# A change to a kernel

A Trainium2 kernel in raw Bass. Each change is traced through the code before it is run; then its result is given, and at the end why.

## The inputs

The reference program's inputs, by name, type and shape:

~~~text
x: float32 [3125, 256]
src: int32 [50000]
dst: int32 [50000]
edge_type_16: int32 [50000]
edge_weight1: float32 [50000, 1]
L0_gnn_w1: float32 [16, 128, 2, 2]
L0_gnn_loop_w1: float32 [256, 256]
L0_gnn_b1: float32 [256]
L0_gnn_w2: float32 [16, 128, 2, 2]
L0_gnn_loop_w2: float32 [256, 256]
L0_gnn_b2: float32 [256]
L0_ffn_Wr: float32 [256, 8]
L0_ffn_br: float32 [8]
L0_ffn_W1: float32 [8, 256, 256]
L0_ffn_b1: float32 [8, 256]
L0_ffn_g1: float32 [8, 256]
L0_ffn_be1: float32 [8, 256]
L0_ffn_m1: float32 [8, 256]
L0_ffn_v1: float32 [8, 256]
L0_ffn_W2: float32 [8, 256, 256]
L0_ffn_b2: float32 [8, 256]
L0_ffn_g2: float32 [8, 256]
L0_ffn_be2: float32 [8, 256]
L0_ffn_m2: float32 [8, 256]
L0_ffn_v2: float32 [8, 256]
L0_ffn_Wo: float32 [8, 256, 256]
L0_ffn_bo: float32 [8, 256]
L1_gnn_W1: float32 [256, 256]
L1_gnn_b1: float32 [256]
L1_gnn_W2: float32 [256, 256]
L1_gnn_att_src: float32 [256]
L1_gnn_att_dst: float32 [256]
L1_gnn_b2: float32 [256]
L1_ffn_Wr: float32 [256, 8]
L1_ffn_br: float32 [8]
L1_ffn_W1: float32 [8, 256, 512]
L1_ffn_b1: float32 [8, 512]
L1_ffn_W2: float32 [8, 512, 256]
L1_ffn_b2: float32 [8, 256]
L1_ffn_gamma: float32 [256]
L1_ffn_beta: float32 [256]
L2_gnn_W_self: float32 [256, 256]
L2_gnn_W_neigh: float32 [256, 256]
L2_ffn_Wg: float32 [256, 8]
L2_ffn_bg: float32 [8]
L2_ffn_W1: float32 [8, 256, 1024]
L2_ffn_b1: float32 [8, 1024]
L2_ffn_W2: float32 [8, 1024, 256]
L2_ffn_b2: float32 [8, 256]
L3_gnn_W1: float32 [256, 256]
L3_gnn_a1_src: float32 [4, 64]
L3_gnn_a1_dst: float32 [4, 64]
L3_gnn_b1: float32 [256]
L3_gnn_ln_g: float32 [256]
L3_gnn_ln_b: float32 [256]
L3_gnn_W2: float32 [256, 256]
L3_gnn_a2_src: float32 [1, 256]
L3_gnn_a2_dst: float32 [1, 256]
L3_gnn_b2: float32 [256]
L3_ffn_attention_mask: float32 [8, 1, 1, 256]
L3_ffn_wr: float32 [256, 1]
L3_ffn_br: float32 [1]
L3_ffn_w1: float32 [256, 1024]
L3_ffn_b1: float32 [1024]
L3_ffn_w2: float32 [1024, 256]
L3_ffn_b2: float32 [256]
~~~

## The kernel

This version passes the check below. Parts that the changes do not touch are left out, as marked.

~~~python
from contextlib import ExitStack
import numpy as np
import concourse.bass as bass
from concourse import mybir
ALU = mybir.AluOpType
ACT = mybir.ActivationFunctionType
AX = mybir.AxisListType.X
F32 = mybir.dt.float32
# ... lines 9 to 14 stand in the diff
N = 3125
NPT = 125
NT = N // NPT
NPAD = NT * P
E = 50000
EC = 392
R = 16
G = 4
PAIR = 2
KT = 440
CB = KT // 4
# ... lines 26 to 31 stand in the diff
TB = 256
NB_X = 32
LN_EPS = 1e-5
assert (E + NT * (PAIR * P - 1)) // (PAIR * P) * PAIR <= KT and NG % RING == 0 and NT % UN == 0
class Chain:
    def __init__(self, eng, sem):
        self.eng, self.sem, self.n = eng, sem, 0
# ... lines 39 to 42 left out
def hold(eng, sem, count):
    eng.wait_ge(sem, count)
    eng.sem_inc(Net.passed[eng.engine], 1)
def start(eng, *sems):
    for sem in sems:
# ... lines 48 to 52 left out
        self.eng, self.sem, self.i, self.per, self.n = eng, sem, i, per, 0
# ... lines 54 to 64 left out
class Phase:
    def __init__(self, nc, tag):
        self.nc, self.tag, self.ctx, self.sems = nc, tag, ExitStack(), []
    def __enter__(self):
        return self
    def __exit__(self, *e):
        self.ctx.close()
        with self.nc.Block() as block:
            @block.sync
            def _(sp):
                for sem in self.sems:
                    sp.sem_clear(sem)
    def sb(self, name, shape, dt=F32):
        return self.ctx.enter_context(self.nc.sbuf_tensor(f"{self.tag}_{name}", shape, dt))
    def sem(self, name):
        self.sems.append(self.ctx.enter_context(self.nc.semaphore(f"{self.tag}_{name}")))
        return self.sems[-1]
    def by_rows(self, name, n):
        return [Net.ctx.enter_context(self.nc.semaphore(f"{self.tag}_{name}{h}")) for h in range(n)]
    def block(self):
        return self.ctx.enter_context(self.nc.Block())
# ... lines 86 to 94 left out
def setup(K):
    nc = K.nc
    with Phase(nc, "setup") as ph:
        loaded, iota_done, consts = ph.sem("loaded"), ph.sem("iota_done"), ph.sem("consts")
        zeroed = ph.sem("zeroed")
        irow = ph.sb("irow", [P, P], I32)
        icol = ph.sb("icol", [P, 1], I32)
        block = ph.block()
        @block.gpsimd
        def _(pool):
            pool.iota(irow[:, :], [[1, P]], base=0, channel_multiplier=0).then_inc(iota_done, 1)
            pool.iota(icol[:, :], [[0, 1]], base=0, channel_multiplier=1).then_inc(iota_done, 1)
# ... lines 107 to 112 stand in the diff
            dve.tensor_copy(K.row_b[:, :], irow[:, :]).then_inc(consts, 1)
            dve.memset(K.ones[:, :], 1.0).then_inc(consts, 1)
            dve.wait_ge(consts, 4)
            dve.tensor_scalar(K.ident[:, :], K.row_f[:, :], K.col_f[:, 0:1], None, ALU.is_equal).then_inc(consts, 1)
            dve.tensor_scalar(K.ident_b[:, :], K.row_f[:, :], K.col_f[:, 0:1], None, ALU.is_equal).then_inc(consts, 1)
            dve.tensor_scalar(K.before[:, :], K.row_f[:, :], K.col_f[:, 0:1], None, ALU.is_gt).then_inc(consts, 1)
        @block.sync
        def _(sp):
            x_rows = K.inp["x"].rearrange("(t p) d -> p t d", p=NPT)
            sp.wait_ge(zeroed, 1)
            sp.dma_start(K.x[0:112, :, :], x_rows[0:112]).then_inc(loaded, 16)
            sp.dma_start(K.x[112:NPT, :, :], x_rows[112:NPT]).then_inc(loaded, 16)
            sp.wait_ge(loaded, 32)
def sort_edges(K, rec, addr):
    nc = K.nc
    with Phase(nc, "sort") as ph:
        loaded, filled, defaults = ph.sem("loaded"), ph.sem("filled"), ph.sem("defaults")
        step, sums, iota_done = ph.sem("step"), ph.sem("sums"), ph.sem("iota_done")
# ... lines 131 to 133 left out
        dst, src, bkt, rank, tmp, tmp2, one = (
# ... lines 135 to 138 left out
        tiles, ends, offs = ph.sb("tiles", [P, NT]), ph.sb("ends", [P, NT]), ph.sb("offs", [P, NT])
# ... lines 140 to 144 left out
        block = ph.block()
# ... lines 146 to 162 left out
        def _(pool):
            pool.iota(kt_i[:, :], [[1, KT]], base=0, channel_multiplier=0).then_inc(iota_done, 1)
            pool.iota(ecol_i[:, :], [[1, EC]], base=0, channel_multiplier=0).then_inc(iota_done, 1)
            pool.iota(bnum_i[:, :], [[1, NT]], base=0, channel_multiplier=0).then_inc(iota_done, 1)
        @block.tensor
        def _(pe):
            pe.wait_ge(placed, 1)
            pe.matmul(ps_tot, K.ones[:, :], rowtot[:, 0, :], start=True, stop=True).then_inc(sums, 1)
            pe.matmul(ps_before, K.before[:, :], rowtot[:, 0, :], start=True, stop=True).then_inc(sums, 1)
        @block.vector
        def _(dve):
# ... lines 174 to 239 left out
            with dve.Fori(0, NT - 1) as b:
                hold(dve, step, link.n + b)
                dve.scalar_tensor_tensor(out=dt[:, :], in0=kt[:, :], scalar=ends[:, bass.ds(b, 1)], in1=dt[:, :],
# ... lines 243 to 248 stand in the diff
        step, turned, copied, stored = (ph.sem(n) for n in ("step", "turned", "copied", "stored"))
        loaded, taken = ph.sem("loaded"), ph.sem("taken")
        s_last, s_last_t, s_last_of, s_counted = (ph.sem(n) for n in ("last", "last_t", "last_of", "counted"))
# ... lines 252 to 259 stand in the diff
        def _(dve):
            dve.wait_ge(loaded, 16)
            dve.tensor_copy(K.rel_row[:, :], rec_sb[:, :, 0]).then_inc(taken, 1)
            dve.tensor_copy(K.src_row[:, :], rec_sb[:, :, 1]).then_inc(taken, 1)
            dve.tensor_copy(K.slot_dst[:, :], rec_sb[:, :, 2]).then_inc(taken, 1)
            dve.tensor_copy(K.slot_w[:, :], rec_sb[:, :, 3]).then_inc(taken, 1)
            dve.wait_ge(taken, 4)
            link = Chain(dve, step)
            link(dve.tensor_scalar(whole[:, :], K.src_row[:, :], 7, None, ALU.logical_shift_right))
            link(dve.tensor_copy(K.src_tile[:, :], whole[:, :]))
# ... lines 270 to 275 stand in the diff
            link(dve.tensor_tensor(last[:, 0:KT - 1], K.in_tile[:, 0:KT - 1], K.in_tile[:, 1:KT], ALU.mult))
            dve.tensor_tensor(last[:, :], K.in_tile[:, :], last[:, :], ALU.subtract).then_inc(s_last, 1)
            for i in range(2):
# ... lines 279 to 286 left out
        def _(pe):
            pe.wait_ge(taken, 4)
            pe.wait_ge(step, 4)
# ... lines 290 to 302 left out
        def _(sp):
            slots = K.rec_dram[0:KT * P, :].rearrange("(p k) c -> p k c", p=P)
            sp.dma_start(rec_sb[:, :, :], slots).then_inc(loaded, 16)
            sp.wait_ge(copied, 8)
            for i in range(2):
                sp.dma_start(K.pair_rows[i].rearrange("(c k) e -> k c e", k=CB), out[:, i, :, :]).then_inc(stored, 16)
            sp.wait_ge(stored, 32)
# ... lines 310 to 312 left out
def relation_tables(K, tag, w_name, loop_name, pre, pre_steps, norm, scatter=None):
    nc = K.nc
    with Phase(nc, tag) as ph:
        loaded, prep, dchain = ph.sem("loaded"), ph.sem("prep"), ph.sem("dchain")
        s_pre, s_tr, s_xt, s_mm = ph.sem("pre"), ph.sem("tr"), ph.sem("xt"), ph.sem("mm")
# ... lines 318 to 323 left out
        bias = ph.sb("bias", [P, D])
        xin, xt = ph.sb("xin", [P, UN, D]), ph.sb("xt", [P, UN, DC, P])
        stage = ph.sb("stage", [P, UN, R, DC, P])
        stats, mv = ph.sb("stats", [P, NT, 6]), ph.sb("mv", [P, NT, 2])
        s_var, s_rstd, s_free = ph.sem("var"), ph.sem("rstd"), ph.sem("free")
        if scatter is not None:
            scattered = ph.by_rows("scattered", 2)
        block = ph.block()
# ... lines 332 to 441 left out
            def _(pool):
                for j in range(EC):
                    pool.indirect_dma_start(K.rec_dram, bass.IndirectOffsetOnAxis(addr[:, j:j + 1], 0),
                                            rec[:, j, :], None).then_inc(scattered[j % 2], 16)
# ... lines 446 to 476 left out
def edge_sum(K, tag, table, rows, weights, count=False, heads=0):
    nc = K.nc
    SLOTS = RING * G
# ... lines 480 to 482 left out
    TCOLS = TW if heads else D
    with Phase(nc, tag) as ph:
        zeroed, s_idx, s_hot, s_mm, s_acc = (ph.sem(n) for n in ("zeroed", "idx", "hot", "mm", "acc"))
        s_one, s_deg = ph.sem("one"), ph.sem("deg")
        gathered = ph.by_rows("gathered", RING)
        ring_idx = ph.sb("ring_idx", [P, RING, G], I32)
        rows_in = ph.sb("rows_in", [P, RING, G, TCOLS])
        hot = ph.sb("hot", [P, RING, G, P])
        hot_b, one_b = ph.sb("hot_b", [P, RING, G, P], BF16), ph.sb("one_b", [P, 1], BF16)
        msg = ph.sb("msg", [P, RING, G, W]) if heads > 1 else rows_in
        block = ph.block()
        per = 2 if count or heads > 1 else 1
        @block.scalar
        def _(act):
            with act.Fori(0, NG // RING) as it:
                for b in range(RING):
                    g = it * RING + b
                    hold(act, s_mm, (g + 1) * G)
                    act.copy(ring_idx[:, b, :], rows[:, bass.ds(g * G, G)]).then_inc(s_idx, 1)
# ... lines 502 to 565 left out
        def _(pe):
# ... lines 567 to 569 left out
            with pe.Fori(0, NG // RING) as it:
                for b in range(RING):
# ... lines 572 to 574 left out
                    for q in range(GP):
# ... lines 576 to 580 left out
                        for i in range(PAIR):
                            u = q * PAIR + i
                            mm = pe.matmul(K.ps[:, bank, 0:W], hot[:, b, u, :], msg[:, b, u, 0:W],
                                           start=i == 0, stop=i == PAIR - 1)
                            if not count:
                                mm.then_inc(s_mm, 1)
                        for i in range(PAIR if count else 0):
# ... lines 588 to 593 stand in the diff
    nc = K.nc
    wide = D * len(w_names) if w_names and not gate_cols else gate_cols
    with Phase(nc, tag) as ph:
        loaded, s_stored = ph.sem("loaded"), ph.sem("stored")
        dchain, bchain, s_var, s_rstd = ph.sem("dchain"), ph.sem("bchain"), ph.sem("var"), ph.sem("rstd")
        s_pre, s_tr, s_xt, s_mm = ph.sem("pre"), ph.sem("tr"), ph.sem("xt"), ph.sem("mm")
        s_ones = ph.sem("ones")
        s_post, s_apost, s_kept, s_exp = ph.sem("post"), ph.sem("apost"), ph.sem("kept"), ph.sem("exp")
# ... lines 602 to 606 left out
        tools.vec, tools.mv, tools.ph, tools.xin = vec, mv, ph, xin
# ... lines 608 to 611 left out
        block = ph.block()
# ... lines 613 to 752 left out
def normed(K):
    def pre(dve, turn, t, u, xin, tools):
        return dve.tensor_scalar(xin, K.x[:, t, :], tools.mv[:, u, 0:1], tools.mv[:, u, 1:2], ALU.subtract, ALU.mult)
    return pre
# ... lines 757 to 769 left out
def dense_experts(K, tag):
    nc = K.nc
    NE = 8
    CH = UN * P
    HF = CH // 2
    with Phase(nc, tag) as ph:
        consts, prep, turned = ph.sem("consts"), ph.sem("prep"), ph.sem("turned")
        w_in = [ph.sem("w_in0"), ph.sem("w_in1")]
        s_one, s_h1, s_two, s_h2, s_out, s_add = (ph.sem(n) for n in ("one", "h1", "two", "h2", "out", "add"))
        s_bias, s_root = ph.sem("bias"), ph.sem("root")
# ... lines 780 to 786 left out
        block = ph.block()
        ES = NE * DC
        order = ["b1", "g1", "be1", "m1", "v1", "b2", "g2", "be2", "m2", "v2"]
        B = {n: cst[:, i, :, :] for i, n in enumerate(order)}
# ... lines 791 to 911 left out
        wide = [P, UN, D]
# ... lines 913 to 917 left out
def edge_weights(K, tag, heads, self_tiles):
# ... lines 919 to 922 left out
    NE = KT // GE
# ... lines 924 to 928 left out
        step, lchain, split = ph.sem("step"), ph.sem("lchain"), ph.sem("split")
        s_hot, s_away, s_raw, s_sel, s_e, s_top, s_red = (
            ph.sem(n) for n in ("hot", "away", "raw", "sel", "e", "top", "red"))
# ... lines 932 to 936 left out
        rows_in, rows_again = [ph.sem(f"rows_in{b}") for b in range(2)], [ph.sem(f"rows_again{b}") for b in range(2)]
# ... lines 938 to 943 left out
        rest = ph.sb("rest", [P, NT, H])
        spare = K.aux[:, :, :].rearrange("p t d -> p (t d)")
# ... lines 946 to 955 left out
        block = ph.block()
# ... lines 957 to 1000 left out
        link = Chain(nc.vector, step)
# ... lines 1002 to 1231 left out
def finish_attention(K, tag, heads, bias_name, relu=False, to_aux=False):
    nc = K.nc
    f = D // heads
    with Phase(nc, tag) as ph:
        loaded, step = ph.sem("loaded"), ph.sem("step")
        bias, total = ph.sb("bias", [P, D]), ph.sb("total", [P, NT, heads])
        block = ph.block()
        @block.sync
        def _(sp):
            sp.dma_start(bias[:, :], K.inp[bias_name].partition_broadcast(P)).then_inc(loaded, 16)
        @block.vector
        def _(dve):
            link = Chain(dve, step)
            rows = K.acc[:, :, 0:heads * (f + 1)].rearrange("p t (h f) -> p t h f", h=heads)
# ... lines 1246 to 1256 left out
def add_mean(K, tag):
    nc = K.nc
    with Phase(nc, tag) as ph:
        step = ph.sem("step")
        weight = ph.sb("weight", [P, NT])
        block = ph.block()
        @block.vector
        def _(dve):
            link = Chain(dve, step)
            sums = K.acc[:, :, 0:D]
            link(dve.tensor_scalar(weight[:, :], K.degree[:, :], 1.0, None, ALU.max))
            link(dve.reciprocal(weight[:, :], weight[:, :]))
# ... lines 1269 to 1302 stand in the diff
    HF = CH // 2
    NCH = NT // UN
    with Phase(nc, tag) as ph:
        w_in = [ph.sem(f"w_in{b}") for b in range(pairs)]
        s_one, s_h, s_out, s_bias, s_add, s_index = (ph.sem(n) for n in ("one", "h", "out", "bias", "add", "index"))
# ... lines 1308 to 1313 left out
        block = ph.block()
# ... lines 1315 to 1317 left out
        def _(sp):
            with sp.Fori(0, turns) as eo:
                for b in range(pairs):
                    ahead(sp, s_add, eo * (pairs * NT))
                    with nc.allow_non_contiguous_dma(reason="biases by partitions"):
                        load(sp, eo, b, w1[:, b, :, :], w2[:, b, :, :], b1[:, b, :], b2[:, b, :], w_in[b])
# ... lines 1324 to 1386 left out
def route_tokens(K, tag):
    nc = K.nc
    NE = 8
    NS = NB_X * TB
    with Phase(nc, tag) as ph:
        step, counted, zeroed, scan = ph.sem("step"), ph.sem("counted"), ph.sem("zeroed"), ph.sem("scan")
        s_mask, s_slots, s_ring, filled, iota_done = (ph.sem(n) for n in ("mask", "slots", "ring", "filled", "iota_done"))
        moved = ph.by_rows("moved", 1)[0]
        ZC = 8
        zero = ph.sb("zero", [P, NS * D // P // ZC])
        real, pad = ph.sb("real", [P, 1]), ph.sb("pad", [P, 1])
        one = ph.sb("one", [P, NT])
        mask, tot, incl, slot, tmp = (ph.sb(n, [P, NT, NE]) for n in ("mask", "tot", "incl", "slot", "tmp"))
        blocks_i, blocks, ends, first = ph.sb("blocks_i", [P, NE], I32), *(ph.sb(n, [P, NE]) for n in ("blocks", "ends", "first"))
# ... lines 1401 to 1405 left out
        block = ph.block()
# ... lines 1407 to 1409 left out
        def _(sp):
            sp.wait_ge(filled, 1)
            cells = K.sorted_x[0:NS, :].rearrange("(p r) d -> p (r d)", p=P).rearrange("p (k c) -> p k c", k=ZC)
            for i in range(ZC):
                sp.dma_start(cells[:, i, :], zero[:, :]).then_inc(zeroed, 16)
            sp.wait_ge(zeroed, ZC * 16)
        @block.tensor
        def _(pe):
            pe.wait_ge(s_mask, 1)
            pe.matmul(ps_before, K.before[:, :], flat(mask), start=True, stop=True).then_inc(counted, 1)
            pe.matmul(ps_tot, K.ones[:, :], flat(mask), start=True, stop=True).then_inc(counted, 1)
# ... lines 1421 to 1489 left out
def sorted_experts(K, tag, load, act, HC):
    nc = K.nc
    QT = TB // P
    with Phase(nc, tag) as ph:
        w_in = [ph.sem(f"w_in{b}") for b in range(2)]
        s_tr, s_xt, s_one, s_h, s_out, s_y, s_free = (ph.sem(n) for n in ("tr", "xt", "one", "h", "out", "y", "free"))
        stored = ph.by_rows("stored", 1)[0]
# ... lines 1497 to 1500 left out
        block = ph.block()
# ... lines 1502 to 1504 left out
        rows = K.sorted_x[0:NB_X * TB, :].rearrange("(n q p) d -> n p q d", q=QT, p=P)
# ... lines 1506 to 1559 left out
        def _(dve):
            dve.sem_inc(s_y, 2 * QT)
            with dve.Fori(0, NB_X // 2) as it:
                for b in range(2):
                    n = it * 2 + b
                    hold(dve, w_in[b], (it + 1) * 80)
                    hold(dve, s_free, n + 1)
                    for q in range(QT):
                        hold(dve, s_out, n * QT + q + 1 + 2 * QT)
                        dve.tensor_tensor(y[:, b, q, :], ps_out[q], b2[:, b, :], ALU.add).then_inc(s_y, 1)
        @block.gpsimd
        def _(pool):
            pool.sem_inc(s_free, 2)
            with pool.Fori(0, NB_X // 2) as it:
                for b in range(2):
                    n = it * 2 + b
                    hold(pool, s_y, (n + 1) * QT + 2 * QT)
                    pool.dma_start(out_rows[bass.ds(n, 1)].rearrange("a p q d -> p (a q) d"), y[:, b, :, :]).then_inc(stored, 16)
                    hold(pool, stored, (n + 1) * 16)
                    pool.sem_inc(s_free, 1)
def combine_experts(K, tag):
    nc = K.nc
    PARTS = 5
    with Phase(nc, tag) as ph:
        s_ring, s_add, lchain = ph.sem("ring"), ph.sem("add"), ph.sem("lchain")
        gathered = ph.by_rows("gathered", PARTS)
        ring_idx = ph.sb("ring_idx", [P, PARTS, 2], I32)
        rows_in = ph.sb("rows_in", [P, PARTS, 2, D])
        block = ph.block()
        @block.gpsimd
        def _(pool):
            with pool.Fori(0, NT // PARTS) as it:
                for b in range(PARTS):
                    t = it * PARTS + b
                    hold(pool, s_add, t + 1)
                    pool.tensor_copy(ring_idx[:, b, :], K.slots[:, :, t]).then_inc(s_ring, 1)
                    hold(pool, s_ring, t + 1)
                    for i in range(2):
                        pool.indirect_dma_start(rows_in[:, b, i, :], None, K.sorted_y,
                                                bass.IndirectOffsetOnAxis(ring_idx[:, b, i:i + 1], 0)).then_inc(gathered[b], 16)
# ... lines 1600 to 1615 left out
def route_two(K, tag):
    nc = K.nc
    NE, CAP = 8, float(-(-N * 5 // (4 * 8)))
    with Phase(nc, tag) as ph:
        loaded, step, s_logits, s_in, s_exp = (ph.sem(n) for n in ("loaded", "step", "logits", "in", "exp"))
# ... lines 1621 to 1623 left out
        one, pair, index = ph.sb("one", [P, 1]), ph.sb("pair", [P, 2]), ph.sb("index", [P, 8], U32)
        s_total = ph.sem("total")
        block = ph.block()
        @block.sync
        def _(sp):
            sp.dma_start(wr[:, :, :], K.inp["L1_ffn_Wr"].rearrange("(c p) e -> p c e", p=P)).then_inc(loaded, 16)
            sp.dma_start(br[:, :], K.inp["L1_ffn_br"].partition_broadcast(P)).then_inc(loaded, 16)
        @block.tensor
        def _(pe):
            pe.wait_ge(loaded, 32)
            pe.wait_ge(s_total, 1)
            for c in range(DC):
                mm = pe.matmul(K.ps[:, 0, 0:NE], total[:, c:c + 1].to_broadcast([P, P]), wr[:, c, :], start=c == 0, stop=c == DC - 1)
            mm.then_inc(s_logits, 1)
        @block.scalar
        def _(sc):
            for i, a in enumerate((p[:, :], p[:, :], pair[:, 1:2])):
                sc.wait_ge(s_in, i + 1)
                sc.activation(a, a, ACT.Exp).then_inc(s_exp, 1)
# ... lines 1643 to 1674 left out
        loaded, chain, s_var, s_rstd = (ph.sem(n) for n in ("loaded", "chain", "var", "rstd"))
        gamma, beta = ph.sb("gamma", [P, D]), ph.sb("beta", [P, D])
        stats, mv = ph.sb("stats", [P, UN, 6]), ph.sb("mv", [P, UN, 2])
        block = ph.block()
        @block.sync
        def _(sp):
            sp.dma_start(gamma[:, :], K.inp[gamma_name].partition_broadcast(P)).then_inc(loaded, 16)
            sp.dma_start(beta[:, :], K.inp[beta_name].partition_broadcast(P)).then_inc(loaded, 16)
        @block.scalar
        def _(sc):
            with sc.Fori(0, NT // UN) as it:
                hold(sc, s_var, it + 1)
                sc.sqrt(mv[:, :, 1], mv[:, :, 1]).then_inc(s_rstd, 1)
# ... lines 1688 to 1709 left out
        wide = [P, UN, cols]
# ... lines 1711 to 1728 left out
        step, s_row, s_copied, s_diag = (ph.sem(n) for n in ("step", "row", "copied", "diag"))
        diag = ph.sb("diag", [P, NT, NPT])
        block = ph.block()
# ... lines 1732 to 1734 left out
        def _(pe):
            pe.wait_ge(s_diag, 1)
            for i, (a, b) in enumerate(cuts):
                pe.matmul(K.ps[:, i, 0:b - a], K.ones[:, :], flat_diag[:, a:b], start=True, stop=True).then_inc(s_row, 1)
        @block.scalar
        def _(sc):
            for i, (a, b) in enumerate(cuts):
                sc.wait_ge(s_row, i + 1)
                sc.copy(flat[:, a:b], K.ps[:, i, 0:b - a]).then_inc(s_copied, 1)
# ... lines 1744 to 1766 left out
        step = ph.sem("step")
        gate = ph.sb("gate", [P, NT])
        block = ph.block()
        @block.vector
        def _(dve):
            link = Chain(dve, step)
            y = K.acc[:, :, 0:D]
            link(dve.scalar_tensor_tensor(out=gate[:, :], in0=K.rank[:, :], scalar=float(count), in1=K.token_w[:, :],
                                          op0=ALU.is_lt, op1=ALU.mult))
            link(dve.tensor_tensor(y, y, gate[:, :].unsqueeze(2).to_broadcast([P, NT, D]), ALU.mult))
            link(dve.tensor_tensor(K.x[:, :, :], K.x[:, :, :], K.aux[:, :, :], ALU.add))
            dve.tensor_tensor(K.x[:, :, :], K.x[:, :, :], y, ALU.add)
# ... lines 1779 to 1781 left out
        loaded, chain, s_var, s_rstd = (ph.sem(n) for n in ("loaded", "chain", "var", "rstd"))
        gamma, beta = ph.sb("gamma", [P, D]), ph.sb("beta", [P, D])
        stats, mv = ph.sb("stats", [P, UN, 6]), ph.sb("mv", [P, UN, 2])
        block = ph.block()
        @block.sync
        def _(sp):
            sp.dma_start(gamma[:, :], K.inp[gamma_name].partition_broadcast(P)).then_inc(loaded, 16)
            sp.dma_start(beta[:, :], K.inp[beta_name].partition_broadcast(P)).then_inc(loaded, 16)
        @block.scalar
        def _(sc):
            with sc.Fori(0, NT // UN) as it:
                hold(sc, s_var, it + 1)
                sc.sqrt(mv[:, :, 1], mv[:, :, 1]).then_inc(s_rstd, 1)
# ... lines 1795 to 1816 left out
        wide = [P, UN, cols]
# ... lines 1818 to 1835 left out
        step, lchain, s_row, s_copied, s_diag = (ph.sem(n) for n in ("step", "lchain", "row", "copied", "diag"))
        diag, rows = ph.sb("diag", [P, NT, NPT]), ph.sb("rows", [P, NT, NPT])
        earlier = ph.sb("earlier", [P, 2 * N])
        found, value, rank = ph.sb("found", [P, N]), ph.sb("value", [P, NT]), ph.sb("rank", [P, NT])
        block = ph.block()
# ... lines 1841 to 1843 left out
        def _(pe):
            pe.wait_ge(s_diag, 1)
            for i, (a, b) in enumerate(cuts):
                pe.matmul(K.ps[:, i, 0:b - a], K.ones[:, :], flat_diag[:, a:b], start=True, stop=True).then_inc(s_row, 1)
        @block.scalar
        def _(sc):
            for i, (a, b) in enumerate(cuts):
                sc.wait_ge(s_row, i + 1)
                sc.copy(flat[:, a:b], K.ps[:, i, 0:b - a]).then_inc(s_copied, 1)
# ... lines 1853 to 1876 left out
def store(K, out):
    nc = K.nc
    with Phase(nc, "store") as ph:
        stored = ph.sem("stored")
        block = ph.block()
        @block.sync
        def _(sp):
            rows = out.rearrange("(t p) d -> p t d", p=NPT)
# ... lines 1885 to 1890 stand in the diff
    ctx = ExitStack()
    with ctx:
        def sb(name, shape, dt=F32):
            return ctx.enter_context(nc.sbuf_tensor(name, shape, dt))
        Net.ctx = ctx
        Net.passed = {e.engine: ctx.enter_context(nc.semaphore(f"passed_{name}")) for name, e in (
            ("sp", nc.sync), ("act", nc.scalar), ("pe", nc.tensor), ("dve", nc.vector), ("pool", nc.gpsimd))}
        K.ps = ctx.enter_context(nc.psum_tensor("ps", [P, 8, 512], F32))
        K.x = sb("x_nodes", [P, NT, D])
        K.acc = sb("acc", [P, NT, TW])
        K.loop_out = K.aux = sb("aux", [P, NT, D])
        K.row_f, K.row_b = sb("row_f", [P, P]), sb("row_b", [P, P], BF16)
        K.col_f = sb("col_f", [P, 1])
        K.ident, K.ident_b = sb("ident", [P, P]), sb("ident_b", [P, P], BF16)
        K.before, K.ones = sb("before", [P, P]), sb("ones", [P, P])
# ... lines 1906 to 1911 stand in the diff
        K.att_table = nc.dram_tensor("att_table", [NPAD, TW], F32).ap()
        K.dinv = sb("dinv", [P, NT])
        K.pair_rows = nc.dram_tensor("pair_rows", [2, KT, P], BF16).ap()
        rel_rows = K.rel_table.rearrange("n r f -> (n r) f")
# ... lines 1916 to 1919 left out
        def pre_hidden(dve, turn, t, u, xin, mv, bias):
# ... lines 1921 to 1923 left out
        with ExitStack() as scope:
            rec = scope.enter_context(nc.sbuf_tensor("rec", [P, EC, 4], F32))
            addr = scope.enter_context(nc.sbuf_tensor("addr", [P, EC], I32))
            sort_edges(K, rec, addr)
            relation_tables(K, "rel1", "L0_gnn_w1", "L0_gnn_loop_w1", pre_norm, 0, True, scatter=(rec, addr))
        K.src_tile, K.tile_f = sb("src_tile", [P, KT]), sb("tile_f", [P, KT])
# ... lines 1930 to 1939 stand in the diff
        node_pass(K, "prep0", ["L0_ffn_Wr"], [("L0_ffn_br", 8)], normed(K), 0, norm=lambda t: K.x[:, t, :],
                  keep_xt=True, batch_post=softmax_gates(K, "L0_ffn_br", 8), batch_steps=4, gate_cols=8)
        dense_experts(K, "experts0")
        K.edge_w = sb("edge_w", [P, KT, 4])
        K.score_src, K.score_dst = sb("score_src", [P, NT, 4]), sb("score_dst", [P, NT, 4])
        degree_roots(K)
        def scaled(dve, turn, t, u, ps, tools):
            return dve.tensor_scalar(K.aux[:, t, :], ps[:, 0:D], K.dinv[:, bass.ds(t, 1)], None, ALU.mult)
        def aux_rows(it):
# ... lines 1949 to 1957 stand in the diff
            turn(dve.tensor_tensor(xin, xin, K.dinv[:, tiles].unsqueeze(2).to_broadcast(wide), ALU.mult))
            turn(dve.tensor_tensor(xin, xin, tools.vec["L1_gnn_b1"][:, :].unsqueeze(1).to_broadcast(wide), ALU.add))
            return dve.tensor_scalar(xin, xin, 0.0, None, ALU.max)
        post, act_post, n = attention_rows(K, 1, "L1_gnn_att_src", "L1_gnn_att_dst")
        node_pass(K, "gat1", ["L1_gnn_W2"], [("L1_gnn_b1", D), ("L1_gnn_att_src", D), ("L1_gnn_att_dst", D)],
                  gcn_out, 3, post=post, post_steps=n, act_post=act_post, table=(K.att_table, acc_rows),
# ... lines 1964 to 1967 left out
        K.pick = sb("pick", [P, 2], I32)
        node_pass(K, "prep1", [], [], normed(K), 0, norm=lambda t: K.x[:, t, :], keep_xt=True, keep_xn=True)
        route_two(K, "route1")
        def load_picked(sp, eo, b, w1, w2, b1, b2, sem):
            e = nc.values_load(K.pick[0:1, b:b + 1], engines=[sp.engine], min_val=0, max_val=7)
            one = bass.ds(e, 1)
            sp.dma_start(w1, K.inp["L1_ffn_W1"][one, :, :].rearrange("a (c p) n -> p (a c) n", p=P)).then_inc(sem, 16)
            sp.dma_start(w2, K.inp["L1_ffn_W2"][one, :, :].rearrange("a (c p) n -> p (a c) n", p=P)).then_inc(sem, 16)
            sp.dma_start(b1, K.inp["L1_ffn_b1"][one, :].rearrange("a (c p) -> p (a c)", p=P)).then_inc(sem, 16)
            sp.dma_start(b2, K.inp["L1_ffn_b2"][one, :].to_broadcast([P, D])).then_inc(sem, 16)
        wide_experts(K, "ffn1", 1, 2, 4, ACT.Gelu, load_picked, K.aux)
        add_normed(K, "res1b", "L1_ffn_gamma", "L1_ffn_beta")
        def max_k(dve, turn, it, ps, tools):
# ... lines 1981 to 1983 left out
            for _ in range(MAXK // 8):
                turn.all([dve.max(best[:, u, :], h[:, u, :]) for u in range(UN)])
                turn.all([dve.match_replace(h[:, u, :], best[:, u, :], h[:, u, :], -BIG) for u in range(UN)])
            turn(dve.scalar_tensor_tensor(out=K.aux[:, tiles, :], in0=h, scalar=-BIG, in1=ps[:, :, 0:D],
# ... lines 1988 to 1995 stand in the diff
        K.sorted_x = nc.dram_tensor("sorted_x", [NB_X * TB + 2 * NPAD, D], F32).ap()
        K.sorted_y = nc.dram_tensor("sorted_y", [NB_X * TB, D], F32).ap()
        def load_expert(sp, e, w1, w2, b1, b2, sem):
            one = bass.ds(e, 1)
            sp.dma_start(w1, K.inp["L2_ffn_W1"][one, :, :].rearrange("a (c p) n -> p (a c) n", p=P)).then_inc(sem, 16)
            sp.dma_start(w2, K.inp["L2_ffn_W2"][one, :, :].rearrange("a (c p) n -> p (a c) n", p=P)).then_inc(sem, 16)
            sp.dma_start(b1, K.inp["L2_ffn_b1"][one, :].rearrange("a (c p) -> p (a c)", p=P)).then_inc(sem, 16)
            sp.dma_start(b2, K.inp["L2_ffn_b2"][one, :].to_broadcast([P, D])).then_inc(sem, 16)
# ... lines 2004 to 2010 left out
        post, act_post, n = attention_rows(K, 4, "L3_gnn_a1_src", "L3_gnn_a1_dst")
        node_pass(K, "gat2", ["L3_gnn_W1"], [("L3_gnn_a1_src", D), ("L3_gnn_a1_dst", D)], normed(K), 0,
                  norm=lambda t: K.x[:, t, :], post=post, post_steps=n, act_post=act_post, table=(K.att_table, acc_rows),
# ... lines 2014 to 2024 left out
        post, act_post, n = attention_rows(K, 1, "L3_gnn_a2_src", "L3_gnn_a2_dst")
# ... lines 2026 to 2031 left out
        K.token_w = sb("token_w", [P, NT])
# ... lines 2033 to 2058 left out
    arrays, inp = {}, {}
# ... lines 2060 to 2064 left out
        inp[name] = nc.dram_tensor(f"in_{name}", list(a.shape), _mybir.dt.from_np(a.dtype), kind="ExternalInput").ap()
# ... lines 2066 to 2069 left out
~~~

## The check

Each version is built for the chip and then run in the instruction-level simulator with its race detector on. The run must end, and the outputs must be finite and agree with the reference within bounds. A version can fail by a data race, a semaphore race, a deadlock, NaN or inf, wrong values, a read of memory that it has not written, or a refusal by the build. The simulator fills memory that was never written with NaN and refuses most reads of bytes that still belong to an earlier tile.

## Change 1, to the kernel above

~~~diff
--- before.py
+++ after.py
@@ -9,6 +9,8 @@
 BF16 = mybir.dt.bfloat16
 I32 = mybir.dt.int32
 U32 = mybir.dt.uint32
+F16 = mybir.dt.float16
+U16 = mybir.dt.uint16
 P = 128
 D = 256
 DC = D // P
@@ -26,6 +28,8 @@
 NG = KT // G
 RING = 5
 UN = 5
+GW = UN * NPT
+SPLIT = 12
 TW = D + 4
 BIG = float(2 ** 100)
 MAXK = 32
@@ -107,6 +111,8 @@
         @block.vector
         def _(dve):
             dve.memset(K.x[:, :, :], 0.0).then_inc(zeroed, 1)
+            dve.memset(K.acc[:, :, D:TW], 0.0)
+            dve.memset(K.degree[:, :], 0.0)
             dve.wait_ge(iota_done, 2)
             dve.tensor_copy(K.col_f[:, :], icol[:, :]).then_inc(consts, 1)
             dve.tensor_copy(K.row_f[:, :], irow[:, :]).then_inc(consts, 1)
@@ -243,6 +249,8 @@
                                          op0=ALU.is_ge, op1=ALU.add).then_inc(step, 1)
             dve.wait_ge(step, link.n + NT - 1)
             dve.tensor_copy(K.tile_of[:, :], dt[:, :])
+            dve.tensor_copy(K.tile_end[:, 0:NT - 1], ends[:, 0:NT - 1])
+            dve.memset(K.tile_end[:, NT - 1:NT], KT)
 def edge_rows(K):
     nc = K.nc
     with Phase(nc, "edge_rows") as ph:
@@ -252,8 +260,12 @@
         rec_sb = ph.sb("rec_sb", [P, KT, 4])
         last = ph.sb("last", [NT, KT], BF16)
         whole, src_p = ph.sb("whole", [P, KT], I32), ph.sb("src_p", [P, KT])
+        columned, columns_i = ph.sem("columned"), ph.sb("columns_i", [P, (NT - SPLIT) * NPT], I32)
         out = ph.sb("out", [CB, 2, 4, P], BF16)
         block = ph.block()
+        @block.gpsimd
+        def _(pool):
+            pool.iota(columns_i[:, :], [[1, (NT - SPLIT) * NPT]], base=0, channel_multiplier=0).then_inc(columned, 1)
         ps_last = K.ps[0:CB, 0, :].bitcast(BF16)[:, 0:4 * 32].rearrange("p (c t) -> p c t", t=32)[:, :, 0:NT]
         ps_count = K.ps[:, 1, 0:NT]
         @block.vector
@@ -270,6 +282,11 @@
             link(dve.tensor_copy(src_p[:, :], K.src_row[:, :]))
             link(dve.scalar_tensor_tensor(out=src_p[:, :], in0=K.src_tile[:, :], scalar=-float(P), in1=src_p[:, :],
                                           op0=ALU.mult, op1=ALU.add))
+            dve.tensor_copy(K.src_part[:, :], src_p[:, :])
+            dve.scalar_tensor_tensor(out=K.cell[:, :], in0=K.src_tile[:, :], scalar=float(NPT), in1=K.slot_dst[:, :],
+                                     op0=ALU.mult, op1=ALU.add)
+            dve.wait_ge(columned, 1)
+            dve.tensor_copy(K.columns[:, :], columns_i[:, :])
             link(dve.tensor_copy(K.tile_f[:, :], K.tile_of[:, :]))
             link(dve.tensor_scalar(K.in_tile[:, :], K.tile_f[0:NT, :], K.col_f[0:NT, 0:1], None, ALU.is_equal))
             link(dve.memset(last[:, KT - 1:KT], 0.0))
@@ -588,6 +605,206 @@
                             u = q * PAIR + i
                             pe.matmul(K.ps[:, bank, D:D + 1], hot_b[:, b, u, :], one_b[:, :], start=i == 0,
                                       stop=i == PAIR - 1, skip_group_check=True).then_inc(s_mm, 1)
+def edge_sum_cells(K, tag, table, rows, weights, first, many):
+    nc = K.nc
+    SLOTS = RING * G
+    BW = 4 * NPT
+    whole, rest = many // 4, many % 4
+    with Phase(nc, tag) as ph:
+        s_zeroed, s_hot, s_mm, s_free = (ph.sem(n) for n in ("zeroed", "hot", "mm", "free"))
+        s_one, s_out, moved, stored = (ph.sem(n) for n in ("one", "out", "moved", "stored"))
+        gathered = ph.by_rows("gathered", RING)
+        rows_in = ph.sb("rows_in", [P, RING, G, D])
+        hot = ph.sb("hot", [P, RING, G, P])
+        hot_src = ph.sb("hot_src", [P, RING, G, P], BF16)
+        hot_cell = ph.sb("hot_cell", [P, RING, G, many * NPT], BF16)
+        zero = ph.sb("zero", [P, BW])
+        stage = K.staged[:, 0:many * GW].rearrange("p (s t n) -> p s t n", t=UN, n=NPT)
+        block = ph.block()
+        outs = 1 + whole + (rest > 0)
+        def sums(side):
+            return K.ps[:, 6, 0:2 * D].rearrange("p (a n) -> p a n", a=2)[:, side, :]
+        def cells(side, j):
+            return K.ps[:, side * 3 + j, 0:BW]
+        def others(side):
+            return K.ps[:, 7, 0:2 * rest * NPT].rearrange("p (a n) -> p a n", a=2)[:, side, :]
+        @block.gpsimd
+        def _(pool):
+            for g in range(NG):
+                b = g % RING
+                if g >= RING:
+                    pool.wait_ge(s_mm, (g + 1) * G)
+                for u in range(G):
+                    k = g * G + u
+                    pool.indirect_dma_start(rows_in[:, b, u, :], None, table,
+                                            bass.IndirectOffsetOnAxis(rows[:, k:k + 1], 0)).then_inc(gathered[b], 16)
+        @block.vector
+        def _(dve):
+            dve.memset(zero[:, :], 0.0).then_inc(s_one, 1)
+            dve.memset(hot_src[:, :, :, P - 2:P - 1], 0.0).then_inc(s_one, 1)
+            dve.memset(hot_src[:, :, :, P - 1:P], 1.0).then_inc(s_one, 1)
+            if first:
+                dve.tensor_scalar(K.cell[:, :], K.cell[:, :], -float(first * NPT), None, ALU.add).then_inc(moved, 1)
+                dve.wait_ge(moved, 1)
+            with dve.Fori(0, NG // RING) as it:
+                for b in range(RING):
+                    g = it * RING + b
+                    hold(dve, s_mm, (g + 1) * G)
+                    for u in range(G):
+                        k = bass.ds(g * G + u, 1)
+                        dve.tensor_scalar(hot[:, b, u, :], K.row_f[:, :], K.slot_dst[:, k], weights[:, k],
+                                          ALU.is_equal, ALU.mult).then_inc(s_hot, 1)
+                        dve.tensor_scalar(hot_src[:, b, u, 0:P - 2], K.row_b[:, 0:P - 2], K.src_part[:, k], None,
+                                          ALU.is_equal).then_inc(s_hot, 1)
+                        dve.tensor_scalar(hot_cell[:, b, u, :], K.columns[:, 0:many * NPT], K.cell[:, k], None,
+                                          ALU.is_equal).then_inc(s_hot, 1)
+        @block.scalar
+        def _(act):
+            act.wait_ge(s_one, 3)
+            for side in range(2):
+                act.copy(sums(side), zero[:, 0:D]).then_inc(s_zeroed, 1)
+                for j in range(whole):
+                    act.copy(cells(side, j), zero[:, :]).then_inc(s_zeroed, 1)
+                if rest:
+                    act.copy(others(side), zero[:, 0:rest * NPT]).then_inc(s_zeroed, 1)
+            for t in range(NT):
+                side, u = t % 2, t % UN
+                end = nc.values_load(K.tile_end[0:1, t:t + 1], engines=[act.engine], min_val=0, max_val=KT)
+                hold(act, s_mm, end + SLOTS)
+                if u == 0 and t > 0:
+                    act.wait_ge(stored, t // UN * 16)
+                act.copy(K.acc[:, t, 0:D], sums(side)).then_inc(s_out, 1)
+                for j in range(whole):
+                    act.copy(stage[:, j * 4:j * 4 + 4, u, :], cells(side, j).rearrange("p (s n) -> p s n", n=NPT)).then_inc(s_out, 1)
+                if rest:
+                    act.copy(stage[:, whole * 4:many, u, :], others(side).rearrange("p (s n) -> p s n", n=NPT)).then_inc(s_out, 1)
+                act.wait_ge(s_out, (t + 1) * outs)
+                for j in range(whole):
+                    act.copy(cells(side, j), zero[:, :])
+                if rest:
+                    act.copy(others(side), zero[:, 0:rest * NPT])
+                act.copy(sums(side), zero[:, 0:D]).then_inc(s_free, 1)
+        @block.sync
+        def _(sp):
+            for g in range(NT // UN):
+                sp.wait_ge(s_out, (g + 1) * UN * outs)
+                sp.dma_start(K.cells[g, first:first + many].rearrange("s p n -> p s n"),
+                             stage[:, :, :, :].rearrange("p s t n -> p s (t n)")).then_inc(stored, 16)
+            sp.wait_ge(stored, NT // UN * 16)
+        @block.tensor
+        def _(pe):
+            pe.sem_inc(s_mm, SLOTS)
+            pe.sem_inc(s_free, 2)
+            pe.wait_ge(s_zeroed, 2 * outs)
+            with pe.Fori(0, NG // RING) as it:
+                for b in range(RING):
+                    g = it * RING + b
+                    hold(pe, gathered[b], (it + 1) * (16 * G))
+                    hold(pe, s_hot, (g + 1) * (G * 3))
+                    for q in range(G // PAIR):
+                        tile = nc.values_load(K.tile_of[0:1, bass.ds(g * G + q * PAIR, 1)], engines=[pe.engine], min_val=0,
+                                              max_val=NT - 1)
+                        side = tile % 2
+                        hold(pe, s_free, tile + 1)
+                        for u in range(q * PAIR, q * PAIR + PAIR):
+                            for j in range(whole):
+                                pe.matmul(K.ps[:, bass.ds(side * 3 + j, 1), 0:BW].rearrange("p a n -> p (a n)"), hot_src[:, b, u, :],
+                                          hot_cell[:, b, u, j * BW:(j + 1) * BW], start=False, stop=True, skip_group_check=True)
+                            if rest:
+                                pe.matmul(K.ps[:, 7, bass.ds(side * (rest * NPT), rest * NPT)], hot_src[:, b, u, :],
+                                          hot_cell[:, b, u, whole * BW:many * NPT], start=False, stop=True, skip_group_check=True)
+                            pe.matmul(K.ps[:, 6, bass.ds(side * D, D)], hot[:, b, u, :], rows_in[:, b, u, :],
+                                      start=False, stop=True, skip_group_check=True).then_inc(s_mm, 1)
+def dense_sum(K, tag, rows, masks=False):
+    nc = K.nc
+    with Phase(nc, tag) as ph:
+        s_wide, s_mm, s_out, s_bits, s_tr, s_flip = (ph.sem(n) for n in ("wide", "mm", "out", "bits", "tr", "flip"))
+        loaded = [ph.sem(f"loaded{b}") for b in range(UN)]
+        stored = [ph.sem(f"stored{b}") for b in range(UN)]
+        cell = ph.sb("cell", [P, UN, GW], U16)
+        wide = ph.sb("wide", [P, UN, GW])
+        if masks:
+            bits = ph.sb("bits", [P, UN, GW], BF16)
+            stage = ph.sb("stage", [P, UN, UN, GW], BF16)
+        block = ph.block()
+        KB = NPT + 1
+        def ps_mask(s):
+            return K.ps[0:NPT, 5 + s % 3, :].bitcast(BF16)[:, 0:UN * P].rearrange("p (t n) -> p t n", n=P)
+        @block.sync
+        def _(sp):
+            sp.sem_inc(s_wide, UN)
+            if masks:
+                sp.sem_inc(s_bits, UN)
+            with sp.Fori(0, NT // UN) as g:
+                for s in range(NT):
+                    c, b = g * NT + s, s % UN
+                    hold(sp, s_wide, c + 1)
+                    if masks:
+                        hold(sp, s_bits, c + 1)
+                    sp.dma_start(cell[:, b, :], K.cells[bass.ds(g, 1), s, :, :].rearrange("a p n -> p (a n)")).then_inc(loaded[b], 16)
+        @block.scalar
+        def _(act):
+            act.sem_inc(s_mm, UN)
+            with act.Fori(0, NT // UN) as g:
+                for s in range(NT):
+                    c, b = g * NT + s, s % UN
+                    hold(act, loaded[b], (g * UN + s // UN + 1) * 16)
+                    hold(act, s_mm, c + 1)
+                    act.copy(wide[:, b, :], cell[:, b, :]).then_inc(s_wide, 1)
+                for u in range(UN):
+                    hold(act, s_mm, (g + 1) * NT + UN)
+                    act.copy(K.acc[0:NPT, g * UN + u, 0:D], K.ps[0:NPT, u, 0:D]).then_inc(s_out, 1)
+        if masks:
+            @block.vector
+            def _(dve):
+                dve.sem_inc(s_tr, UN)
+                def flip(c, s):
+                    hold(dve, s_tr, c + 1 + UN)
+                    dve.tensor_scalar(stage[0:NPT, s // UN, :, (s % UN) * NPT:(s % UN + 1) * NPT], ps_mask(s)[:, :, 0:NPT],
+                                      -1.0, BIG, ALU.add, ALU.mult).then_inc(s_flip, 1)
+                for b in range(UN):
+                    dve.sem_inc(stored[b], 16)
+                with dve.Fori(0, NT // UN) as g:
+                    for s in range(NT + 1):
+                        c = g * NT + s
+                        if s < NT:
+                            b = s % UN
+                            hold(dve, loaded[b], (g * UN + s // UN + 1) * 16)
+                            hold(dve, s_tr, c + 1)
+                            dve.tensor_scalar(bits[0:KB, b, :], cell[0:KB, b, :], 1.0, None, ALU.min).then_inc(s_bits, 1)
+                        if s > 0:
+                            if (s - 1) % UN == 0:
+                                hold(dve, stored[(s - 1) // UN], (g + 1) * 16)
+                            flip(g * NT + s - 1, s - 1)
+            @block.gpsimd
+            def _(pool):
+                with pool.Fori(0, NT // UN) as g:
+                    for q in range(UN):
+                        hold(pool, s_flip, g * NT + (q + 1) * UN + 1)
+                        pool.dma_start(K.masks[bass.ds(g * UN, UN), 0:NPT, q * GW:(q + 1) * GW].rearrange("t p n -> p t n"),
+                                       stage[0:NPT, q, :, :]).then_inc(stored[q], 16)
+                for q in range(UN):
+                    pool.wait_ge(stored[q], (NT // UN + 1) * 16)
+        @block.tensor
+        def _(pe):
+            pe.sem_inc(s_out, 1)
+            pe.sem_inc(s_flip, 1)
+            with pe.Fori(0, NT // UN) as g:
+                for s in range(NT):
+                    c, b = g * NT + s, s % UN
+                    hold(pe, s_wide, c + 1 + UN)
+                    if s == 0:
+                        hold(pe, s_out, g * UN + 1)
+                    for u in range(UN):
+                        mm = pe.matmul(K.ps[0:NPT, u, 0:D], wide[0:NPT, b, u * NPT:(u + 1) * NPT], rows[0:NPT, s, :],
+                                       start=s == 0, stop=s == NT - 1)
+                    mm.then_inc(s_mm, 1)
+                    if masks:
+                        hold(pe, s_bits, c + 1 + UN)
+                        hold(pe, s_flip, c - 1 if s > 2 else c + 1)
+                        for u in range(UN):
+                            mm = pe.transpose(ps_mask(s)[:, u, 0:KB], bits[0:KB, b, u * NPT:(u + 1) * NPT], K.ident_b[0:KB, 0:KB])
+                        mm.then_inc(s_tr, 1)
 def node_pass(K, tag, w_names, vectors, pre, pre_steps, norm=None, post=None, post_steps=0, act_post=None,
               table=None, keep_xt=False, keep_xn=False, batch_post=None, batch_steps=0, gate_cols=0, gates_exp=True,
               ones_cols=None):
@@ -1269,34 +1486,58 @@
             link(dve.tensor_tensor(sums, sums, weight[:, :].unsqueeze(2).to_broadcast([P, NT, D]), ALU.mult))
             dve.tensor_tensor(K.x[:, :, :], K.x[:, :, :], sums, ALU.add)
 def degree_roots(K):
+    nc = K.nc
     with Phase(K.nc, "dinv") as ph:
-        a, b = ph.sem("a"), ph.sem("b")
-        block = ph.block()
+        a, b, loaded, s_wide, s_mm = (ph.sem(n) for n in ("a", "b", "loaded", "wide", "mm"))
+        totals = ph.sb("totals", [NT, NT // UN, GW], U16)
+        wide = ph.sb("wide", [NT, NT // UN, GW])
+        block = ph.block()
+        @block.sync
+        def _(sp):
+            sp.dma_start(totals[:, :, :], K.cells[:, :, P - 1, :].rearrange("g s n -> s g n")).then_inc(loaded, 16)
+        @block.tensor
+        def _(pe):
+            pe.wait_ge(s_wide, 1)
+            for t in range(NT):
+                mm = pe.matmul(K.ps[0:NPT, 0, t:t + 1], wide[:, t // UN, t % UN * NPT:(t % UN + 1) * NPT], K.ones[0:NT, 0:1],
+                               start=True, stop=True)
+            mm.then_inc(s_mm, 1)
         @block.vector
         def _(dve):
+            dve.wait_ge(loaded, 16)
+            dve.tensor_copy(wide[:, :, :], totals[:, :, :]).then_inc(s_wide, 1)
+            dve.wait_ge(s_mm, 1)
+            dve.tensor_copy(K.degree[0:NPT, :], K.ps[0:NPT, 0, 0:NT]).then_inc(a, 1)
+            dve.wait_ge(a, 1)
             dve.tensor_scalar(K.dinv[:, :], K.degree[:, :], 1.0, None, ALU.add).then_inc(a, 1)
             dve.wait_ge(b, 1)
             dve.reciprocal(K.dinv[:, :], K.dinv[:, :]).then_inc(a, 1)
         @block.scalar
         def _(act):
-            act.wait_ge(a, 1)
+            act.wait_ge(a, 2)
             act.sqrt(K.dinv[:, :], K.dinv[:, :]).then_inc(b, 1)
 def residual(K, tag, bias_name):
     nc = K.nc
     with Phase(nc, tag) as ph:
-        loaded, step = ph.sem("loaded"), ph.sem("step")
+        loaded, step, cleared, x_loaded = ph.sem("loaded"), ph.sem("step"), ph.sem("cleared"), ph.sem("x_loaded")
         bias = ph.sb("bias", [P, D])
         block = ph.block()
         @block.sync
         def _(sp):
+            x_rows = K.inp["x"].rearrange("(t p) d -> p t d", p=NPT)
+            sp.wait_ge(cleared, 1)
+            sp.dma_start(K.x[0:112, :, :], x_rows[0:112]).then_inc(x_loaded, 16)
+            sp.dma_start(K.x[112:NPT, :, :], x_rows[112:NPT]).then_inc(x_loaded, 16)
             sp.dma_start(bias[:, :], K.inp[bias_name].partition_broadcast(P)).then_inc(loaded, 16)
         @block.vector
         def _(dve):
             link = Chain(dve, step)
-            link(dve.tensor_tensor(K.x[:, :, :], K.x[:, :, :], K.acc[:, :, 0:D], ALU.add))
-            link(dve.tensor_tensor(K.x[:, :, :], K.x[:, :, :], K.loop_out[:, :, :], ALU.add))
+            dve.memset(K.x[96:P, :, :], 0.0).then_inc(cleared, 1)
+            link(dve.tensor_tensor(K.aux[:, :, :], K.acc[:, :, 0:D], K.aux[:, :, :], ALU.add))
             dve.wait_ge(loaded, 16)
-            link(dve.tensor_tensor(K.x[:, :, :], K.x[:, :, :], bias[:, :].unsqueeze(1).to_broadcast([P, NT, D]), ALU.add))
+            link(dve.tensor_tensor(K.aux[:, :, :], K.aux[:, :, :], bias[:, :].unsqueeze(1).to_broadcast([P, NT, D]), ALU.add))
+            dve.wait_ge(x_loaded, 32)
+            link(dve.tensor_tensor(K.x[:, :, :], K.x[:, :, :], K.aux[:, :, :], ALU.add))
 def wide_experts(K, tag, turns, pairs, HC, act, load, target, beside=None):
     nc = K.nc
     CH = UN * P
@@ -1885,6 +2126,15 @@
             sp.dma_start(rows[0:112], K.x[0:112, :, :]).then_inc(stored, 16)
             sp.dma_start(rows[112:NPT], K.x[112:NPT, :, :]).then_inc(stored, 16)
             sp.wait_ge(stored, 32)
+def relations(K, rel_rows, pre_hidden):
+    spare = K.x[:, :, :].rearrange("p t d -> p (t d)")
+    K.staged = spare.bitcast(U16)[:, 0:(NT - SPLIT) * GW]
+    K.columns = spare.bitcast(F16)[:, 8200:8200 + (NT - SPLIT) * NPT]
+    K.src_part, K.cell = spare[:, 4920:4920 + KT], spare[:, 5360:5360 + KT]
+    edge_rows(K)
+    edge_sum_cells(K, "sum1", rel_rows, K.rel_row, K.slot_w, 0, SPLIT)
+    relation_tables(K, "rel2", "L0_gnn_w2", "L0_gnn_loop_w2", pre_hidden, 2, False)
+    edge_sum_cells(K, "sum2", rel_rows, K.rel_row, K.slot_w, SPLIT, NT - SPLIT)
 def build(nc, inp, out):
     K = Net()
     K.nc, K.inp = nc, inp
@@ -1906,6 +2156,9 @@
         K.tile_of, K.rel_row, K.src_row = (sb(n, [P, KT], I32) for n in ("tile_of", "rel_row", "src_row"))
         K.slot_dst, K.slot_w = sb("slot_dst", [P, KT]), sb("slot_w", [P, KT])
         K.degree = sb("degree", [P, NT])
+        K.tile_end = sb("tile_end", [P, NT], I32)
+        K.cells = nc.dram_tensor("cells", [NT // UN, NT, P, GW], U16).ap()
+        K.masks = nc.dram_tensor("masks", [NT, P, N], BF16).ap()
         K.rec_dram = nc.dram_tensor("rec_dram", [KT * P + EC, 4], F32).ap()
         K.rel_table = nc.dram_tensor("rel_table", [NPAD, R, D], F32).ap()
         K.node_table = nc.dram_tensor("node_table", [NPAD, D], F32).ap()
@@ -1930,10 +2183,7 @@
         K.in_tile = sb("in_tile", [NT, KT], BF16)
         K.last_of = sb("last_of", [CB, 4, NT])
         K.no_edge = sb("no_edge", [P, NT])
-        edge_rows(K)
-        edge_sum(K, "sum1", rel_rows, K.rel_row, K.slot_w, count=True)
-        relation_tables(K, "rel2", "L0_gnn_w2", "L0_gnn_loop_w2", pre_hidden, 2, False)
-        edge_sum(K, "sum2", rel_rows, K.rel_row, K.slot_w)
+        relations(K, rel_rows, pre_hidden)
         residual(K, "res0", "L0_gnn_b2")
         K.xt = sb("xt_nodes", [P, DC, NPAD])
         K.gate = sb("gate", [P, NT, 8])
@@ -1949,9 +2199,8 @@
             return K.aux[:, bass.ds(it * UN, UN), :]
         def acc_rows(it):
             return K.acc[:, bass.ds(it * UN, UN), :]
-        node_pass(K, "gcn", ["L1_gnn_W1"], [], normed(K), 0, norm=lambda t: K.x[:, t, :], post=scaled,
-                  table=(K.node_table, aux_rows))
-        edge_sum(K, "sum3", K.node_table, K.src_row, None)
+        node_pass(K, "gcn", ["L1_gnn_W1"], [], normed(K), 0, norm=lambda t: K.x[:, t, :], post=scaled)
+        dense_sum(K, "sum3", K.aux, masks=True)
         def gcn_out(dve, turn, it, xin, tools):
             tiles, wide = bass.ds(it * UN, UN), [P, UN, D]
             turn(dve.tensor_tensor(xin, K.acc[:, tiles, 0:D], K.aux[:, tiles, :], ALU.add))
@@ -1988,8 +2237,8 @@
                                           op0=ALU.is_equal, op1=ALU.mult))
             return dve.tensor_tensor(K.x[:, tiles, :], K.x[:, tiles, :], ps[:, :, D:2 * D], ALU.add)
         node_pass(K, "sage", ["L2_gnn_W_neigh", "L2_gnn_W_self"], [], normed(K), 0, norm=lambda t: K.x[:, t, :],
-                  post=max_k, post_steps=2 + MAXK // 4 * UN, table=(K.node_table, aux_rows))
-        edge_sum(K, "sum4", K.node_table, K.src_row, None)
+                  post=max_k, post_steps=2 + MAXK // 4 * UN)
+        dense_sum(K, "sum4", K.aux)
         add_mean(K, "res2")
         K.slots, K.slot_gate = sb("slots", [P, 2, NT], I32), sb("slot_gate", [P, 2, NT])
         K.block_expert = sb("block_expert", [P, NB_X], I32)
~~~

### Trace

1. Hunks in order.
- Constants: GW = 625, SPLIT = 12.
- setup: memsets of K.acc[:, :, D:TW] and K.degree.
- sort_edges: writes K.tile_end.
- edge_rows: iota to columns_i (semaphore columned); writes K.src_part, K.cell, K.columns.
- edge_sum_cells (new): banks 0-5 for cells, 6 for sums, 7 for the rest; semaphores s_mm, s_free, s_out, stored, gathered.
- dense_sum (new): banks 0-4 for sums, 5-7 for transposes; K.cells, K.masks.
- degree_roots: degree from K.cells, bank 0.
- residual: x reloaded, sum taken in K.aux.
- relations: views of K.x.
- build: new tensors; sum1 to sum4 replaced.

2. Views of K.x: 6400 fp32 words per partition, 25600 bytes. `K.staged` takes 13*625 = 8125 u16, ending at byte 16250. `K.columns` runs from byte 16400 to 19650. `K.src_part` is words 4920 to 5360 (from byte 19680) and `K.cell` 5360 to 5800. Nothing overlaps. Columns go up to 1624, which f16 holds exactly. x is destroyed after rel1; residual reloads it. pre_hidden's body is left out.

3. edge_rows: do the unlinked writes shift a count? `pe.wait_ge(step, 4)` counts links, and the four links up to src_p stay first, so it does not move. K.columns is copied after `dve.wait_ge(columned, 1)`. What slot_dst holds in padding slots is set in left-out lines; a value such as 127 would alias another cell, but no printed line decides it.

4. tile_end: `ends[b]` is the slot at which tile b ends, since tile_of adds `kt >= ends`. The last entry is KT = 440. ACT's `hold(act, s_mm, end + SLOTS)` then means every slot of tile t is summed, as s_mm starts at 20 and gains one per slot.

5. Rings of edge_sum_cells. The pool at g = 5 waits s_mm 24, so slots 0-3 are consumed; at g = 109 it waits 440, so group 104 is. DVE uses the same figure with the initial 20. gathered[b] gains 64 a trip and PE waits (it+1)*64; the next batch cannot start before PE consumed this one. s_hot gains 12 a group, and PE waits (g+1)*12. The three initial memsets reach PE through s_one 3 and s_zeroed. These close.

6. stored: ACT at t = 5 waits 16, at t = 20 waits 64. DMA g is issued after s_out of tile 5g+4, itself after that wait, so only one store is in flight. It closes.

7. Accumulation with start=False: the regions are zeroed by ACT before any matmul. The Trainium skill's PSUM page allows memset zero with no first_mm, because adding to zero and overwriting agree. No NaN enters here.

8. Sides of edge_sum_cells. PE takes `side = tile % 2` and `hold(pe, s_free, tile + 1)`. s_free starts at 2, so tile 1 needs 2 and passes with nothing freed; tile 2 needs 3, so tile 0 must be freed. With tile 0 done, ACT runs `act.copy(K.acc[:, 0, 0:D], sums(0))` and later `act.copy(sums(0), zero...)`, while PE is free to run tile 1. Do these meet in a bank? cells(0, j) is banks 0-2 and cells(1, j) banks 3-5: separate. But sums(side) is `K.ps[:, 6, 0:2 * D]` split in two: side 0 is columns 0-255 and side 1 columns 256-511 of the same 2 KiB bank 6, on all 128 partitions. PE writes `K.ps[:, 6, bass.ds(side * D, D)]`.

9. Does any line order ACT's access of bank 6 for tile 0 against PE's write for tile 1? ACT waits only for s_mm at the end of tile 0. PE waits only gathered, s_hot and s_free 2, which its own `pe.sem_inc(s_free, 2)` already meets. The hot ring runs up to 20 slots ahead, so tile 1's operands are normally ready. Nothing orders them. The PSUM page of the Trainium skill says that two engines on one bank and quadrant collide even at disjoint columns, and that guarding goes by bank. The same holds at a middle tile, t = 12 against 13, and at t = 23 against 24. In sum2, rest = 1 puts both sides in bank 7 too (columns 0-124 and 125-249).

10. A second look at the same release: the zero copies of cells carry no increment, and only the last, of sums, increments s_free. The skill calls the ScalarE queue strict FIFO, and the increment fires on the last copy's completion, so the earlier copies sit ahead of it in that queue. This is weaker than bank 6 as a suspicion.

11. dense_sum. sp waits s_wide and s_bits c+1 (initial 5), so chunk c-5 is read before reuse. PE at s = 0 waits s_out g*5+1, so all five ACT copies are done before banks 0-4 are rewritten. Transposes use bank 5 + s%3: for s > 2 PE waits s_flip c-1, meaning flips to c-3 are done; at s = 0 it waits for all, covering s = 24 and s = 0 both in bank 5. DVE reads one bank while PE writes another. stored[q] starts at 16 and DVE waits (g+1)*16 before rewriting the stage. No cycle appears: DVE at s writes bits before flipping s-1, and PE needs exactly those.

12. Operands there: the transpose is bf16 in and out, 126 columns, even, at 256-byte steps, which suits the paired writes. wide reads rows 0-124 only. cell reads 128 rows; both sums together write all 25 source tiles of all 128 rows.

13. degree_roots: a goes 1, 2, 3; ACT waits 2 and DVE waits b 1. residual: DVE's read of x waits x_loaded 32, whose DMAs follow `cleared`, so memset precedes add. Both close.

14. Space at sum2: rows_in 20480, hot 10240, hot_src 5120, hot_cell 65000, zero 2000, about 103 KB, beside roughly 94 KB visible persistent: under 208 KiB by more than 5.

15. Weighing: the only printed access without an ordering is bank 6 (and 7 in sum2) between ACT draining one side and PE filling the other. It would arise already in sum1 at tile 1, before any wrong value could be compared. If only bytes count as a conflict, the sides are disjoint and the rest appears to hold. The forecast is a PSUM bank conflict, with real doubt.

Verdict before the run: it fails with a data race (chance of passing: 45 in 100).

### Result

The version failed with a data race.

~~~text
PsumBankConflict: PSUM bank conflict (core 0): Activation READ(ps) and the earlier PE WRITE(ps) both use PSUM bank 6, partitions 0-31, and nothing orders them: the earlier instruction is PE instruction #398 and engine Activation is only synchronized with PE instructions through #382.
Prior Instruction I-6041 :  PE Matmult out=[dt.float32@ps_set:R[PE_tmp_6035][[4096, 128], [1, 256]]] in=[dt.float32@sum1_rows_in_set+4864:[[5120, 128], [1, 256]], dt.float32@sum1_hot_set+2432:[[2560, 128], [1, 128]]] start_tensor_calc=False stop_tensor_calc=True tile_size=(128, 128) tile_position=(0, 0)  update:S[sum1_mm]++1
Current Instruction I-4788 : ACT TensorCopy out=[dt.float32@acc_set:[[6500, 128], [1, 256]]] in=[dt.float32@ps_set+3072:[[4096, 128], [1, 256]]]  update:S[sum1_out]++1
~~~

## Trying a fix

Step 9 names it. The read at `ps_set+3072` (6 * 512) is `sums(0)`, copied to tile 0 of `K.acc`; PE #398 lies beyond the synchronized #382. Giving each side its own bank, 6 or 7, for `sums` and `others` together also removes sum2's sharing of bank 7.

~~~diff
--- before.py
+++ after.py
@@ -624,9 +624,9 @@
         outs = 1 + whole + (rest > 0)
         def sums(side):
-            return K.ps[:, 6, 0:2 * D].rearrange("p (a n) -> p a n", a=2)[:, side, :]
+            return K.ps[:, 6 + side, 0:D]
         def cells(side, j):
             return K.ps[:, side * 3 + j, 0:BW]
         def others(side):
-            return K.ps[:, 7, 0:2 * rest * NPT].rearrange("p (a n) -> p a n", a=2)[:, side, :]
+            return K.ps[:, 6 + side, D:D + rest * NPT]
         @block.gpsimd
         def _(pool):
@@ -712,7 +712,7 @@
                                           hot_cell[:, b, u, j * BW:(j + 1) * BW], start=False, stop=True, skip_group_check=True)
                             if rest:
-                                pe.matmul(K.ps[:, 7, bass.ds(side * (rest * NPT), rest * NPT)], hot_src[:, b, u, :],
+                                pe.matmul(K.ps[:, bass.ds(side + 6, 1), D:D + rest * NPT].rearrange("p a n -> p (a n)"), hot_src[:, b, u, :],
                                           hot_cell[:, b, u, whole * BW:many * NPT], start=False, stop=True, skip_group_check=True)
-                            pe.matmul(K.ps[:, 6, bass.ds(side * D, D)], hot[:, b, u, :], rows_in[:, b, u, :],
+                            pe.matmul(K.ps[:, bass.ds(side + 6, 1), 0:D].rearrange("p a n -> p (a n)"), hot[:, b, u, :], rows_in[:, b, u, :],
                                       start=False, stop=True, skip_group_check=True).then_inc(s_mm, 1)
 def dense_sum(K, tag, rows, masks=False):
~~~

Side 0 now owns banks 0-2 and 6, side 1 banks 3-5 and 7, so `s_zeroed`, `s_free` and `s_mm` order every meeting in a bank. In sum2 a side's bank holds 256 + 125 = 381 columns, under 512. All regions are still zeroed, and no count changes. The remaining risk is a fault that the early stop hid, in dense_sum or in the padding slots' unprinted values; success is more likely than not. Chance of passing: 77 in 100.

The patched version stopped with an error in the simulator.

~~~text
RuntimeError: Attempt to update semaphore #248 sum3_stored0 in software dma but it must start at 0 and instead its value is 16
~~~

### A second try, on top of the first

The first cause held: no bank conflict is reported and the run reaches sum3, so a second fault that the first hid now shows. In dense_sum, `dve.sem_inc(stored[b], 16)` presets the semaphores, and then the pool's `dma_start` to `K.masks`, a software DMA, increments `stored[q]`. Semaphore 248, `sum3_stored0`, therefore holds 16 where the DMA demands 0; the Trainium skill's DMA page asks for 0 at first use too. The preset only lets the first trip pass `(g + 1) * 16`. Without it, trip g must wait for `g * 16`, and the pool's last wait is `NT // UN * 16`, 80. The other printed pool DMAs take semaphores from `by_rows`, which no phase clears or reuses; `stored` here came from `ph.sem`, so it likely needs the same.

~~~diff
--- before.py
+++ after.py
@@ -721,5 +721,5 @@
         s_wide, s_mm, s_out, s_bits, s_tr, s_flip = (ph.sem(n) for n in ("wide", "mm", "out", "bits", "tr", "flip"))
         loaded = [ph.sem(f"loaded{b}") for b in range(UN)]
-        stored = [ph.sem(f"stored{b}") for b in range(UN)]
+        stored = ph.by_rows("stored", UN) if masks else []
         cell = ph.sb("cell", [P, UN, GW], U16)
         wide = ph.sb("wide", [P, UN, GW])
@@ -763,6 +763,4 @@
                     dve.tensor_scalar(stage[0:NPT, s // UN, :, (s % UN) * NPT:(s % UN + 1) * NPT], ps_mask(s)[:, :, 0:NPT],
                                       -1.0, BIG, ALU.add, ALU.mult).then_inc(s_flip, 1)
-                for b in range(UN):
-                    dve.sem_inc(stored[b], 16)
                 with dve.Fori(0, NT // UN) as g:
                     for s in range(NT + 1):
@@ -775,5 +773,5 @@
                         if s > 0:
                             if (s - 1) % UN == 0:
-                                hold(dve, stored[(s - 1) // UN], (g + 1) * 16)
+                                hold(dve, stored[(s - 1) // UN], g * 16)
                             flip(g * NT + s - 1, s - 1)
             @block.gpsimd
@@ -785,5 +783,5 @@
                                        stage[0:NPT, q, :, :]).then_inc(stored[q], 16)
                 for q in range(UN):
-                    pool.wait_ge(stored[q], (NT // UN + 1) * 16)
+                    pool.wait_ge(stored[q], NT // UN * 16)
         @block.tensor
         def _(pe):
~~~

Each `stored[q]` starts at 0 and gains 16 a trip, so waiting for `g * 16` before refilling its stage asks for exactly the earlier stores; the next increment comes after DVE's flips, hence after that wait. Five semaphores now stay allocated, but sum3 and sum4 no longer keep ten for `gathered`. Remaining risks are values and later phases not yet reached; a pass is more likely than not. Chance of passing: 77 in 100.

The patched version passed the check.

The first run confirms the bank repair through sum1 and sum2; the second, not run on a chip, passes the whole check. Both faults are cured: the banks are separate, and `stored[q]` counts only its own stores, with the same order as before. Nothing of the change is given up, though five semaphores stay allocated to the end. No run tested `by_rows` apart from dropping the preset, so its need is unproven.

## Why change 1 failed

The first rule is to order two engines by PSUM bank and quadrant, not by bytes; it comes from the message and the Trainium skill's PSUM page. In `edge_sum_cells` the waits on `s_free` and `s_mm` leave ACT's accesses for one tile unordered against PE's writes for the next tile, which use the other side, so they suffice only while no bank holds both. That layout is new with the change: `edge_sum` picked its `bank` in a left-out line. That page measured PE-write against ScalarE-read at disjoint columns raising the error with wrong reads, so a chip would be harmed too where the two accesses overlap in time.

The second rule, from the second message and the skill's DMA page, is that a software DMA's semaphore must be 0 at its first DMA use. Where a ring starts free, the credit belongs in the awaited count or on a compute semaphore: `sorted_experts` presets `s_free` and leaves its DMA semaphore `stored` alone. Before the change sum3 went through `edge_sum`, and none of its printed lines presets `gathered`.

The trace in hindsight. The forecast was right. Steps 8 and 9 decided it: bank 6 shared by both sides, and `s_free` 2 already met for tile 1. The result settles step 15's doubt whether only bytes count: the sides are disjoint columns and were still refused. Step 9's second case, bank 7 in sum2, was never reached in the failing version, and the patched version gives each side its own bank there.

Step 11 recorded that `stored[q]` starts at 16 and checked only the ordering; it did not ask whether a semaphore of a pool DMA may start there. That second fault showed only once the first was gone. Step 3's padding slots and the body of pre_hidden that step 2 left open rest on left-out lines; the patched version's pass shows no wrong value from either.

To carry over. When a kernel alternates two PSUM accumulators so that PE fills one while another engine drains the other, compute the bank and quadrants of each: two column ranges of one bank in the same 32-partition quadrant need an ordering just as overlapping bytes do. And when a ring's initial credit is given by presetting a semaphore, check that no software DMA increments that semaphore.
